# A change to a kernel

A Trainium2 kernel in raw Bass. Each change is traced through the code before it is run; then its result is given, and at the end why.

## The inputs

From the reference program:

~~~python
kernel_name = 'mk_seq_preln_d2_jaxref_r8_9fd5c4'
~~~

The reference program's inputs, by name, type and shape:

~~~text
L0_attn_hidden_states: float32 [1, 1024, 256]
L0_attn_w_qkv: float32 [256, 8192]
L0_attn_w_z: float32 [256, 4096]
L0_attn_w_b: float32 [256, 32]
L0_attn_w_a: float32 [256, 32]
L0_attn_conv_w: float32 [8192, 4]
L0_attn_dt_bias: float32 [32]
L0_attn_A_log: float32 [32]
L0_attn_norm_gamma: float32 [128]
L0_attn_w_out: float32 [4096, 256]
L0_ffn_W1: float32 [512, 256]
L0_ffn_b1: float32 [512]
L0_ffn_W2: float32 [512, 512]
L0_ffn_b2: float32 [512]
L0_ffn_W3: float32 [256, 512]
L0_ffn_b3: float32 [256]
L1_attn_Wq: float32 [256, 256]
L1_attn_bq: float32 [256]
L1_attn_Wk: float32 [256, 256]
L1_attn_bk: float32 [256]
L1_attn_Wv: float32 [256, 256]
L1_attn_bv: float32 [256]
L1_attn_Wo: float32 [256, 256]
L1_attn_bo: float32 [256]
L1_ffn_w_norm: float32 [256]
L1_ffn_w_router: float32 [256, 32]
L1_ffn_w_gate: float32 [32, 256, 176]
L1_ffn_w_up: float32 [32, 256, 176]
L1_ffn_w_down: float32 [32, 176, 256]
L1_ffn_sw_gate: float32 [256, 704]
L1_ffn_sw_up: float32 [256, 704]
L1_ffn_sw_down: float32 [704, 256]
L1_ffn_w_shared_gate: float32 [256, 1]
~~~

## The kernel

This version passes the check below. Parts that the changes do not touch are left out, as marked.

~~~python
from contextlib import ExitStack
import concourse.bass as bass
from concourse import mybir
ALU = mybir.AluOpType
ACT = mybir.ActivationFunctionType
AX_X = mybir.AxisListType.X
F32 = mybir.dt.float32
U32 = mybir.dt.uint32
P = 128
T = 1024
D = 256
KD = D // P
NT = T // P
# ... lines 14 to 28 left out
    def sem(self, name, stage=None):
        stage = stage or self.stage
        if self.outer:
            return self.outer.sem(name, stage)
        self.sems.append(self.stack.enter_context(self.nc.semaphore(f"{stage}_{name}")))
        return self.sems[-1]
# ... lines 35 to 46 left out
def layernorm_transposed(nc, a, x, hT, ident, eps, prefetch=None, rms_weight=None, weight_ready=None, xn=None, x_loaded=(), ident_loaded=None):
# ... lines 48 to 126 left out
HK = 16
HD = 2
C = NT
IT = C * HD
BLK = 32
NB = P // BLK
HALF = P // 2
G_, NGAM, GAM, TAIL, GAMC, BETA = range(6)
NQ = 6
STEPS = range(HK + 2)
INVERT = range(0, HK)
AHEAD = range(0, HK - 1)
SCAN = range(1, HK + 1)
FINISH = range(2, HK + 2)
class Uses:
    def __init__(self, sem, names, steps, before=0):
        self.sem, self.names = sem, names if callable(names) else (lambda h: names)
        self.steps, self.start = steps, {}
# ... lines 145 to 148 left out
    def base(self, h):
        return self.start[h]
    def done(self, h, name):
        return self.start[h] + list(self.names(h)).index(name) + 1
    def end(self, h):
        return self.start[h + 1]
    def ahead(self, h, name):
        return self.done(h, name) - 1
QUANTA = [(c, part) for c in range(C) for part in range(3) if (c, part) != (0, 0)]
NQUANTA = len(QUANTA)
def rows(text, n=NQUANTA):
    table = {int(k): names.split() for k, names in (line.split(":") for line in text.strip().splitlines())}
    return [table.get(k, []) for k in range(n)]
def banked(table):
    return [[(name.split("/")[0], int(name.split("/")[1])) for name in row] for row in table]
PE_PLAN = banked(rows("""
0: z0/0
# ... lines 166 to 172 stand in the diff
8: kk1/0
9: attn0/1
10: attn1/2
# ... lines 176 to 185 left out
21: out2/2
22: out3/1
# ... lines 188 to 194 stand in the diff
7: decay0/3 decay1/0 decay2/1 decay3/2 p6/-1 p7/-1
8: attn0/1
# ... lines 197 to 251 left out
ACT_SECOND = [[name for name in LATER if LATER[name] == k] + [name for name in row if name not in LATER] for k, row in enumerate(ACT_PLAN)]
ACT_LAST = rows("""
# ... lines 254 to 264 stand in the diff
8: tap10
9: tap11
10: tap12
11: scales attn0
# ... lines 269 to 275 left out
20: inverse0 out0
21: tap32 out1
# ... lines 278 to 286 stand in the diff
8: attn0
9: attn1
10: turn scales tap30 tap31 tap32
16: inverse0
17: inverse1
# ... lines 292 to 307 stand in the diff
    return {0: PE_FIRST, 1: PE_SECOND, HK + 1: PE_LAST}.get(h, PE_PLAN)
def bank_of(h, name):
    return next(b for row in plan(h) for n, b in row if n == name)
def bank_plan(h, bank):
    return [name for row in plan(h) for name, b in row if b == bank and belongs(h, name)]
def pe_row(h, k):
# ... lines 314 to 319 stand in the diff
    with ExitStack() as stack:
        a = Alloc(nc, stack, "gdn")
        first = {"w_in": a.sb("w_in", [P, KD, 4 * P]), "w_ba": a.sb("w_ba", [P, KD, 64]), "conv_w": a.sb("conv_w", [P, HK, 4, 4]),
                 "dt_bias": a.sb("dt_bias", [P, 32]), "A_log": a.sb("A_log", [P, 32]), "gamma": a.sb("gamma", [P, 1]),
                 "own_row": a.sb("own_row", [P, BLK // 2, BLK])}
        loaded = {n: a.sem(f"{n}_loaded") for n in list(first) + CONSTS}
        x_loaded = [a.sem(f"x{i}_loaded") for i in range(4)]
        tiles = NT // len(x_loaded)
        def load(sp, n):
            src = d[n][0] if n == "w_in" else d[n]
            sp.dma_start(first[n][:], src.to_broadcast([P, 32]) if n in ("dt_bias", "A_log") else src).then_inc(loaded[n], 16)
        def first_loads(sp):
            for i, s in enumerate(x_loaded):
                mine = slice(tiles * i, tiles * (i + 1))
# ... lines 334 to 347 left out
def heads(nc, outer, a, x, hT, consts, d, first, loaded, lend, bqk, s_attn):
    ident, upto = consts["ident"], consts["upto"]
    w_in, conv_w, gamma, own_row = (first[n] for n in ("w_in", "conv_w", "gamma", "own_row"))
    coef = a.sb("coef", [P, NQ, HK, IT])
# ... lines 352 to 355 left out
    w_z = a.sb("w_z", [P, KD, HD * P])
    w_o = a.sb("w_o", [P, HD, D])
    y = [a.sb(f"y{j}", [P, T]) for j in range(4)]
    kT = [a.sb(f"kT{i}", [P, T]) for i in range(3)]
    qT = [a.sb(f"qT{i}", [P, T]) for i in range(2)]
    k_tok = [a.sb(f"k_tok{i}", [P, C, P]) for i in range(2)]
# ... lines 362 to 365 left out
    q_root = [a.sb(f"q_root{i}", [P, C]) for i in range(2)]
# ... lines 367 to 386 left out
    X = a.sb("X", [P, HD, P])
    O1 = a.sb("O1", [P, HD, P])
    Dl = a.sb("Dl", [P, HD, P])
    Dt = a.sb("Dt", [P, HD, P])
# ... lines 391 to 397 left out
    fac = a.sb("fac", [P, IT])
    ogT = a.sb("ogT", [P, 2, NB, C, BLK])
# ... lines 400 to 406 stand in the diff
        ap, at, out = ap.rearrange("p a b -> p (a b)"), 0, []
        for n in sizes:
# ... lines 409 to 419 left out
    cum_rows = nc.dram_tensor("cum_dram", (2, HK * IT, P), F32, kind="Internal").ap()
# ... lines 421 to 430 left out
    bank = [a.psum([P, 4, P]) for i in range(4)]
    bank_a = a.psum([P, 4, P])
# ... lines 433 to 438 left out
    def per_head(sem, *names, before=0, steps=INVERT):
        return Uses(a.sem(sem), names, steps, before)
    full = [Uses(a.sem(f"bank{b}_full"), lambda h, b=b: bank_plan(h, b), STEPS) for b in range(4)]
# ... lines 442 to 449 stand in the diff
    pair_full = per_head("pair_full", "0", "1", "2", "3", before=4, steps=AHEAD)
    pair_base = per_head("pair_base_written", "0", "1", "2", "3", before=4, steps=AHEAD)
    conv_done = per_head("conv_tap_done", *[f"{j}{t}" for j in range(4) for t in range(3)], before=12, steps=AHEAD)
    w_in_ready = per_head("w_in_loaded", "w", steps=AHEAD)
    w_z_ready = per_head("w_z_loaded", "w", steps=SCAN)
    w_o_ready = per_head("w_o_loaded", "w", steps=FINISH)
    k_ready = per_head("keys_ready", "k", before=1, steps=AHEAD)
# ... lines 457 to 469 left out
    u_loaded = per_head("inverse_blocks_loaded", "0", "1", "2", "3")
    xh_ready = per_head("inverse_blocks_turned", "0", "2", "1")
    x10_ready = per_head("x10_written", "it")
    uf_ready = per_head("inverse_decayed", "0", "1")
    tail_dve = Uses(a.sem("tail_vector"), ["rqs", "rq2", "var0", "var", "fac"], FINISH)
# ... lines 475 to 485 stand in the diff
    gamma_in = per_head("output_weights_scaled", "it", steps=FINISH)
    stats, mv = a.sb("ln_stats", [P, NT, 6]), a.sb("ln_mv", [P, NT, 2])
    spread, root, rstd, shift = (a.sb(f"ln_{n}", [P, NT]) for n in ("spread", "root", "rstd", "shift"))
    ln = Uf[0][:].rearrange("p a b -> p (a b)").rearrange("p (t n) -> p t n", n=D)
    ln_bank = [bank_a, bank_b] + [pair[:, 512 * u:512 * u + 512].rearrange("p (a b) -> p a b", b=P) for u in range(2)]
# ... lines 491 to 502 left out
    s_out, s_sum = a.sem("mlp_out_ready"), a.sem("mlp_out_added")
    s_first_kk, s_first_kneg = (a.sem(n) for n in ("first_kk", "first_kneg"))
    def flat(ap):
        return ap.rearrange("p a b -> p (a b)")
    def wait(eng, use, value, times=1):
        if value > 0:
            eng.wait_ge(use.sem, value * times)
    with nc.Block() as block:
        @block.sync
        def _(sp):
# ... lines 513 to 519 left out
            def load_key_blocks(h):
                if h > 1:
                    sp.wait_ge(xd_stored.sem, xd_stored.base(h) * 16)
                sp.wait_ge(kd_stored.sem, kd_stored.end(h) * 16)
                for g in range(4):
                    sp.dma_start(A0[32 * g:32 * g + 32].rearrange("p i j -> p (i j)"),
                                 kd.rearrange("c b i j -> (c b) (i j)")).then_inc(blk_loaded.sem, 16)
            def gate_rows(h):
                for sign, rows in enumerate([row_to, row_from]):
                    src = cum_rows[sign, IT * h:IT * (h + 1)].rearrange("(g s) t -> g s t", g=4)
# ... lines 530 to 554 left out
            def key_block_stores(h):
                for name in ("kk0", "kk1"):
# ... lines 557 to 573 stand in the diff
                for b in range(NB):
                    src = v_s[h % 2][BLK * b:BLK * (b + 1)].rearrange("p q e c j -> p q (e c j)")
                    sp.dma_start(v_rows[:, :, b].rearrange("q i f -> i q f"), src).then_inc(vt_stored.sem, 16)
            def load_values(h):
                sp.wait_ge(vt_stored.sem, vt_stored.end(h) * 16)
                sp.dma_start(v_s[h % 2][:].rearrange("p a e c j -> p (a e c j)"),
                             v_rows.rearrange("q i a f -> (q i) (a f)")).then_inc(vt_loaded.sem, 16)
            def store_outputs(h, u):
                sp.wait_ge(ot_staged.sem, ot_staged.done(h, str(u)))
                wait(sp, ot_loaded[u], ot_loaded[u].base(h), 16)
                for b in range(NB):
                    src = ogT[BLK * b:BLK * (b + 1), u].rearrange("p a i j -> p a (i j)")
                    sp.dma_start(og_cols[u][:, :, b].rearrange("a i f -> i a f"), src).then_inc(ot_stored[u].sem, 16)
            def load_outputs(h, u):
# ... lines 588 to 642 stand in the diff
                        src = d["x"].rearrange("(t p) n -> p t n", p=P)[:, 2 * u:2 * u + 2]
                        sp.dma_start(x_in[u].rearrange("p (t n) -> p t n", n=D), src).then_inc(s_x_in, 16)
                    sp.wait_ge(a_free.sem, a_free.end(h))
                    sp.wait_ge(b_full.sem, b_full.end(h))
                    sp.wait_ge(uf_ready.sem, uf_ready.end(h))
                    sp.wait_ge(q_norm_ready.sem, q_norm_ready.end(h))
                    for n, tile in mlp_tiles.items():
                        src = d[f"mlp_{n}"]
# ... lines 651 to 655 left out
        def _(pe):
# ... lines 657 to 668 left out
            def norms(out, squares):
# ... lines 670 to 679 left out
            def scan_quantum(h, c, part):
                old, cs = (h - 1) % 2, slice(c * P, (c + 1) * P)
                if part == 0:
                    pe.wait_ge(a_free.sem, a_free.ahead(h, f"ks{c}"))
                    pe.matmul(flat(bank_a[:, 0:2]), kT[(h - 1) % 3][:, cs], flat(S[:]), start=True, stop=True).then_inc(a_full.sem, 1)
                    pe.wait_ge(b_free.sem, b_free.ahead(h, f"qs{c}"))
                    pe.matmul(flat(bank_b[:, 0:2]), qT[old][:, cs], flat(S[:]), start=True, stop=True).then_inc(b_full.sem, 1)
                elif part == 1:
                    if h == 1 and c == 0:
# ... lines 689 to 695 stand in the diff
                        rhs = X[:, e] if c else v_s[old][:, :, e, 0]
# ... lines 697 to 710 stand in the diff
                u = int(name[-1]) if name[-1].isdigit() else 0
                par = h % 2
                if name.startswith("p"):
                    if u == 0:
                        pe.wait_ge(w_in_ready.sem, w_in_ready.done(h, "w") * 16)
                    if h == 0 and u % 2 == 0:
                        pe.wait_ge(conv_done.sem, 3 if u == 0 else 12 if u == 2 else conv_done.done(0, f"{u // 2 - 2}2"))
                    elif u % 2 == 0:
                        pe.wait_ge(conv_done.sem, conv_done.ahead(h, f"{u // 2}0"))
# ... lines 720 to 727 stand in the diff
                    pe.wait_ge(k_ready.sem, k_ready.done(h, "k"))
                elif name == "norm_q":
                    pe.wait_ge(act_ready.sem, act_ready.done(h, "sq"))
                elif name == "decay0":
                    pe.wait_ge(s_rows[par], 32 * (h // 2 + 1))
                    for g in range(1, 4):
                        more = free[bank_of(h, f"decay{g}")]
                        wait(pe, more, more.ahead(h, f"decay{g}"))
# ... lines 736 to 753 left out
                    pe.wait_ge(x10_ready.sem, x10_ready.done(h, "it"))
# ... lines 755 to 770 left out
                elif name.startswith("kk"):
                    key_products(bank[b], u, kT[(h + 1) % 3]).then_inc(full[b].sem, 1)
                elif name == "decay0":
                    for s in range(4):
                        for g in range(4):
                            r, out = slice(32 * g, 32 * g + 2), bank[bank_of(h, f"decay{g}")]
                            ins = pe.matmul(out[:, s], row_from[par][r, s], row_to[par][r, s], start=True, stop=True)
                            if s == 3:
# ... lines 779 to 784 stand in the diff
                    ins.then_inc(full[b].sem, 1)
                elif name.startswith("out") and h <= HK:
                    f = slice(P * (u % 2), P * (u % 2) + P)
                    for e in range(HD):
                        ins = pe.matmul(flat(bank[b][:]), w_o[:, e, f], ogT[:, u // 2].rearrange("p q (c e) j -> p e c q j", e=HD)[:, e],
                                        start=e == 0, stop=e == HD - 1)
                    ins.then_inc(full[b].sem, 1)
# ... lines 792 to 939 left out
        def _(act):
# ... lines 941 to 943 left out
            def keys(h, taps):
                act.wait_ge(conv_done.sem, taps)
                act.activation(kT[h % 3][:], y[0][:], ACT.Silu).then_inc(k_ready.sem, 1)
            def key_norms(h):
                act.wait_ge(cb_step.sem, cb_step.done(h, "turned"))
                wait(act, k_root_ready, k_root_ready.base(h))
                for b in range(NB):
                    r = slice(BLK * b, BLK * (b + 1))
                    act.activation(k_norm[r], nd_t[r, b:BLK:NB], ACT.Copy).then_inc(k_norm_ready.sem, 1)
            def scan_quantum(h, c, part):
                if part == 0:
                    act.wait_ge(b_full.sem, b_full.done(h, f"qs{c}"))
                    for e in range(HD):
                        i = c * HD + e
# ... lines 958 to 968 stand in the diff
            def squares(h, c):
                act.wait_ge(og_ready.sem, og_ready.done(h, f"og{c}"))
                if c == 0 and h in FINISH:
                    act.wait_ge(tail_dve.sem, tail_dve.done(h, "var0"))
                for e in range(HD):
                    wait(act, sq_ready, sq_ready.ahead(h, f"sq{c}{e}"))
                    act.activation(junk[:], og[(h - 1) % 2][:, c * HD + e], ACT.Square,
                                   accum_out=ms[:, c * HD + e:c * HD + e + 1]).then_inc(sq_ready.sem, 1)
            def evacuate(h, name):
                par = h % 2
                u = int(name[-1]) if name[-1].isdigit() else 0
                if name.startswith("exp"):
                    b = bank_of(h, f"decay{u}")
                    act.wait_ge(free[b].sem, free[b].done(h, f"decay{u}"))
                    part = flat(Dm[:, 4 * u:4 * u + 4])
# ... lines 984 to 988 left out
                        act.wait_ge(full[b].sem, full[b].done(h, "norm_q"))
# ... lines 990 to 1109 left out
        def _(dve):
# ... lines 1111 to 1118 left out
            def scan_quantum(h, c, part):
                old, it = (h - 1) % 2, c * HD
                if part == 0:
                    dve.wait_ge(a_full.sem, a_full.done(h, f"ks{c}"))
                    if c == 1:
                        dve.wait_ge(v_scaled.sem, v_scaled.end(h - 1))
                    for e in range(HD):
                        out, src = (t[:, e].rearrange("p (a j) -> p a j", j=BLK) for t in (X, bank_a))
# ... lines 1127 to 1136 stand in the diff
                    elif c < C - 1:
                        dve.wait_ge(a_full.sem, a_full.done(h, f"su{c}"))
                        for e in range(HD):
                            ins = dve.scalar_tensor_tensor(S[:, e], S[:, e], coef[:, GAMC, h - 1, it + e:it + e + 1],
                                                           bank_a[:, e], ALU.mult, ALU.add)
                        ins.then_inc(a_free.sem, 1)
# ... lines 1143 to 1147 left out
                    mine = og[old][:, it:it + 2]
# ... lines 1149 to 1171 left out
            def decay_inverse(h, u):
                b = bank_of(h, f"u7_{u}")
                dve.wait_ge(free[b].sem, free[b].done(h, f"u7_{u}"))
                part = Uf[h % 2][:].rearrange("p (e c) i -> p e c i", e=HD)[:, :, 4 * u:4 * u + 4]
                mine = Dm[:].rearrange("p (c e) i -> p e c i", e=HD)[:, :, 4 * u:4 * u + 4]
                dve.tensor_tensor(part, part, mine, ALU.mult).then_inc(uf_ready.sem, 1)
            def norm_factors(h):
                dve.wait_ge(tail_pow.sem, tail_pow.done(h, "it"))
                dve.tensor_tensor(fac[:].rearrange("p (c e) -> p c e", e=HD), rs[:].rearrange("p (c e) -> p c e", e=HD),
                                  bc_last(rqs[:], HD), ALU.mult).then_inc(tail_dve.sem, 1)
# ... lines 1182 to 1192 stand in the diff
                    dve.transpose(v_s[par][:, :, u].rearrange("p q c j -> p c q j"), src).then_inc(vt_staged.sem, 1)
                    return
                if name.startswith("ot"):
                    dve.wait_ge(normed.sem, normed.done(h, str(2 * u + 1)))
                    src = og[par][:, C * u:C * (u + 1)].rearrange("p i (a j) -> p i a j", j=BLK)
                    dve.transpose(ogT[:, u].rearrange("p a i j -> p i a j"), src).then_inc(ot_staged.sem, 1)
# ... lines 1199 to 1212 left out
                if name == "scales":
                    block_scales(h + 1)
                    return
                if name.startswith("inverse"):
# ... lines 1217 to 1223 stand in the diff
                    wait(dve, q_root_ready, q_root_ready.base(h))
                    dve.tensor_scalar(q_norm[:], q_rows[:, :, 0], EPS, None, ALU.add).then_inc(q_norm_ready.sem, 1)
                elif name.startswith("out") and h == 2:
                    dve.wait_ge(full[b].sem, full[b].done(h, name))
                    dve.tensor_copy(sum_T[:, u % 2, 512 * (u // 2):512 * (u // 2) + 512], flat(bank[b][:])).then_inc(free[b].sem, 1)
                elif name.startswith("out"):
                    dve.wait_ge(full[b].sem, full[b].done(h, name))
# ... lines 1231 to 1235 left out
                elif name.startswith("attn"):
                    dve.wait_ge(full[b].sem, full[b].done(h, name))
                    dve.wait_ge(dm_ready.sem, dm_ready.done(h, str(2 * u + 1)))
                    for j in range(4):
                        it = 2 * (4 * u + j)
# ... lines 1241 to 1243 left out
                dve.wait_ge(q_root_ready.sem, q_root_ready.done(h - 2, "it"))
# ... lines 1245 to 1327 left out
            dve.wait_ge(tail_pow.sem, tail_pow.done(last, "it"))
# ... lines 1329 to 1362 left out
        def _(pool):
            def normalize(h, u):
                if u == 0:
                    pool.wait_ge(tail_dve.sem, tail_dve.done(h, "fac"))
                mine = og[h % 2][:, 4 * u:4 * u + 4]
                pool.tensor_tensor(mine, mine, bc_last(fac[:, 4 * u:4 * u + 4], P), ALU.mult).then_inc(normed.sem, 1)
# ... lines 1369 to 1404 left out
            pool.wait_ge(loaded["upto"], 16)
            pool.tensor_scalar(limit[:], upto[:], 1e30, -1e30, ALU.mult, ALU.add).then_inc(s_limit, 1)
# ... lines 1407 to 1425 stand in the diff
    return [lend[:, n * KD * D:(n + 1) * KD * D].rearrange("p (k n) -> p k n", k=KD) for n in range(4)]
def attention(nc, x, hT, consts, d, buf, sums, s_zeroed, s_sums, lend, bqk, s_attn, load_experts):
    ident = consts["ident"]
    with ExitStack() as stack:
# ... lines 1430 to 1459 left out
        bank = [score[0][:, 0:512], score[1][:, 0:512], flip[0][:].rearrange("p a b -> p (a b)"), mix[0][:]]
# ... lines 1461 to 1520 left out
        s_ftw, s_o, s_add = a.sem("featsT_written"), a.sem("out_ready"), a.sem("out_added")
        out_bank = [score[0][:, 0:512], score[0][:, 512:1024], score[1][:, 0:512], score[1][:, 512:1024]]
        with nc.Block() as block:
# ... lines 1524 to 1627 left out
            def _(dve):
# ... lines 1629 to 1660 left out
                dve.wait_ge(s_add, NT // 2)
        a.clear_sems()
E = 32
TOPK = 4
FE = 176
FH = FE // 2
FS = 704
# ... lines 1668 to 1674 stand in the diff
    ident = consts["ident"]
    with ExitStack() as stack:
# ... lines 1677 to 1682 left out
        rows = a.sb("rows", [P, NT, XW])
# ... lines 1684 to 1698 left out
        def prefetch(sp):
            for n in names:
                src = d[f"moe_{n}"]
# ... lines 1702 to 1713 left out
    before_, ones = consts["before"], a.sb("ones", [P, P])
# ... lines 1715 to 1739 left out
    s_gp, s_upp, s_silu, s_hsh, s_down, s_add = (a.sem(n) for n in ("gate_ready", "up_ready", "silu_written", "hidden_written",
                                                                 "down_ready", "shared_added"))
# ... lines 1742 to 1872 left out
UN = 4
UB = 6
def experts(nc, a, x, consts, w_gu, gu_loaded, spare, spare_loaded, sums, s_sums, out, be, wd, s_be, s_wd, load_rows, load_down):
    ident = consts["ident"]
# ... lines 1877 to 1883 left out
    part = [a.sb(f"part{i}", [P, NT, D]) for i in range(SUMS)]
# ... lines 1885 to 1887 left out
    yb = [a.psum([P, 512]) for i in range(2)]
    s_tb, s_bt, s_gb, s_sg, s_hh = (a.sem(n) for n in ("rows_flipped", "rowsT_written", "hidden_ready", "silu_written", "hidden_written"))
# ... lines 1890 to 1897 stand in the diff
            for e in range(UN, E):
                ahead = e + UB - UN
                if ahead < E:
                    sp.wait_ge(s_ys, ahead - UB + 1)
                    sp.wait_ge(s_place, ahead - UB + 1)
# ... lines 1903 to 1919 stand in the diff
        @block.gpsimd
        def _(pool):
# ... lines 1922 to 1978 left out
        def _(dve):
# ... lines 1980 to 2003 left out
            for e in range(E + 1):
                if e + 2 < E:
                    rows_out(e + 2)
                if e + 1 < E:
                    hidden(e + 1)
# ... lines 2009 to 2023 stand in the diff
                act.wait_ge(s_gb, e + 1)
                if e >= UN:
# ... lines 2026 to 2038 left out
def program(nc, d, out, stages=4):
    with ExitStack() as stack:
# ... lines 2041 to 2045 left out
        sums = [nc.dram_tensor(f"expert_sum{i}", (T + P, D), F32, kind="Internal").ap() for i in range(SUMS)]
# ... lines 2047 to 2063 left out
        s_out = a.sem("out_written")
# ... lines 2065 to 2130 left out
~~~

## The check

Each version is built for the chip and then run in the instruction-level simulator with its race detector on. The run must end, and the outputs must be finite and agree with the reference within bounds. A version can fail by a data race, a semaphore race, a deadlock, NaN or inf, wrong values, a read of memory that it has not written, or a refusal by the build. The simulator fills memory that was never written with NaN and refuses most reads of bytes that still belong to an earlier tile. The race detector takes semaphore waits and drains, with what follows from them, as order. Queue order serves between TensorE's matmuls and transposes, except in the row-tile case below; on another engine it does not order a compute instruction's write after an earlier compute instruction's read, whatever the distance. It also counts as data races, when nothing orders them, two engines on one PSUM bank and 32-partition quadrant, reads included; two matmuls from different row tiles of one tiling mode into one bank and quadrant; and two Pool instructions in which different Q7 cores both read or both write the same 16 partitions, the cores being counted from each operand's start partition. A wait on an engine's compute instruction covers its earlier compute instructions. Most reads of SBUF or PSUM bytes last written under another tensor's name are refused, padding included.

## Change 1, to the kernel above

~~~diff
--- before.py
+++ after.py
@@ -166,7 +166,7 @@
 1: p0/-1
 2: norm_q/0 p1/-1
 3: z1/3
-4: z2/2
+4: z2/2 k0/1 k1/0
 5: decay0/3 decay1/0 decay2/1 decay3/2
 6: p2/-1
 7: kk0/3 p3/-1
@@ -188,7 +188,8 @@
 """))
 PE_FIRST = banked(rows("""
 1: p0/-1 p1/-1
-2: norm_q/0
+2: norm_q/0 k0/1
+3: k1/2
 4: p2/-1 p3/-1
 5: kk0/3 p4/-1 p5/-1
 6: kk1/0
@@ -254,11 +255,10 @@
 0: gamma flip0 flip1 flip2 flip3
 """)
 DVE_PLAN = rows("""
-0: kt
 1: variance
 2: norm_q
 3: tap00 tap01
-4: tap02
+4: tap02 k0 k1
 5: decay0 decay1 vt0
 6: decay2 decay3 vt1
 7: factors turn
@@ -278,9 +278,8 @@
 22: inverse1 out2 out3
 """)
 DVE_FIRST = rows("""
-0: kt
-2: norm_q tap00 tap01 tap02
-3: vt0
+2: norm_q k0 tap00 tap01 tap02
+3: k1 vt0
 4: vt1
 6: tap10 tap11 tap12
 7: decay0 decay1 decay2 decay3 tap20 tap21 tap22
@@ -292,16 +291,26 @@
 """)
 DVE_SECOND = [[name for name in row if name != "turn"] for row in DVE_PLAN]
 DVE_SECOND[13] = ["turn"] + DVE_SECOND[13]
+SP_FIRST = """values_out values_in products_out inverse_out products_in inverse_in gates w_in""".split()
+SP_PLAN = """inverse_out inverse_in values_out values_in products_out products_in
+outputs_out0 outputs_in0 w_z gates outputs_out1 outputs_in1 w_in w_o""".split()
+POOL_PLAN = """q_root pow norm0 norm1 norm2 norm3 scale solve""".split()
 def belongs(h, name):
     if name.startswith("z"):
         return h in SCAN
     if name.startswith("flip"):
         return h == HK + 1
+    if name in ("w_in", "gates"):
+        return h + 2 < HK
+    if name == "w_z":
+        return h in SCAN and h < HK
+    if name in ("pow", "norm0", "norm1", "norm2", "norm3", "w_o") or name.startswith("outputs"):
+        return h in FINISH and h <= HK
     if name.startswith(("out", "gamma")):
         return h in FINISH
     if name.startswith(("ot", "variance", "factors")):
         return h in FINISH and h <= HK
-    if name.startswith(("kk", "p", "base", "tap", "keys", "norms", "scales")):
+    if name.startswith(("kk", "p", "solve", "base", "tap", "keys", "norms", "scales")):
         return h in AHEAD
     return h in INVERT
 def plan(h):
@@ -314,6 +323,10 @@
     return [name for name, b in plan(h)[k] if belongs(h, name)]
 def act_row(h, k):
     return [name for name in {0: ACT_FIRST, 1: ACT_SECOND, HK + 1: ACT_LAST}.get(h, ACT_PLAN)[k] if belongs(h, name)]
+def sp_row(h):
+    return [name for name in (SP_PLAN if h else SP_FIRST) if belongs(h, name)]
+def pool_row(h):
+    return [name for name in POOL_PLAN if belongs(h, name)]
 def dve_row(h, k):
     return [name for name in {0: DVE_FIRST, 1: DVE_SECOND}.get(h, DVE_PLAN)[k] if belongs(h, name)]
 def gated_delta(nc, x, hT, consts, d, lend, bqk, s_attn):
@@ -400,7 +413,6 @@
     ogT_last = ogT[:].rearrange("p h q i j -> p (h q i j)").rearrange("p (a b) -> p a b", b=P)
     sum_T = x[:].rearrange("p a b -> p (a b)").rearrange("p (f t) -> p f t", f=KD)
     x_in = [y[u // 2][:, 512 * (u % 2):512 * (u % 2) + 512] for u in range(4)]
-    k_rows = nc.dram_tensor("keys_by_tokens", (BLK, NB * C, NB, BLK), F32, kind="Internal").ap()
     v_rows = nc.dram_tensor("values_by_tokens", (NB, BLK, NB, HD * C * BLK), F32, kind="Internal").ap()
     og_cols = [nc.dram_tensor(f"outputs_by_features{i}", (NB, BLK, NB, C * BLK), F32, kind="Internal").ap() for i in range(2)]
     def parts(ap, sizes):
@@ -442,8 +454,9 @@
     free = [Uses(a.sem(f"bank{b}_free"), lambda h, b=b: bank_plan(h, b), STEPS) for b in range(4)]
     a_names = ["tx0", "su0"] + [f"{n}{c}" for c in range(1, C) for n in ("ks", "tx", "su")][:-1]
     b_names = ["o0"] + [f"{n}{c}" for c in range(1, C) for n in ("qs", "o")]
-    a_full, a_free = per_head("scan_a_full", *a_names, steps=SCAN), per_head("scan_a_free", *a_names, steps=SCAN)
+    a_full, a_free = per_head("scan_a_full", *a_names, steps=SCAN), per_head("scan_a_free", *[n for n in a_names if n[:2] != "tx"], steps=SCAN)
     b_full, b_free = per_head("scan_b_full", *b_names, steps=SCAN), per_head("scan_b_free", *b_names, steps=SCAN)
+    dl_ready = per_head("delta_ready", *[f"dl{c}" for c in range(C)], steps=SCAN)
     dt_ready = per_head("dt_ready", *[f"dt{c}" for c in range(C - 1)], steps=SCAN)
     og_ready = per_head("og_ready", *[f"og{c}" for c in range(C)], steps=SCAN)
     sq_ready = per_head("squares_summed", *[f"sq{c}{e}" for c in range(C) for e in range(HD)], steps=SCAN)
@@ -475,11 +488,11 @@
     normed = Uses(a.sem("outputs_normalised"), ["0", "1", "2", "3"], FINISH)
     tail_pow = per_head("tail_pow", "it", steps=FINISH)
     s_const = a.sem("constants_ready")
-    kt_staged, vt_staged, ot_staged = (per_head(f"{n}_blocks_turned", *names, steps=steps) for n, names, steps in (
-        ("keys", ["it"], INVERT), ("values", ["0", "1"], INVERT), ("outputs", ["0", "1"], range(2, HK + 1))))
-    kt_stored, vt_stored = (per_head(f"{n}_blocks_stored", "0", "1", "2", "3") for n in ("keys", "values"))
+    vt_staged, ot_staged = (per_head(f"{n}_blocks_turned", *names, steps=steps) for n, names, steps in (
+        ("values", ["0", "1"], INVERT), ("outputs", ["0", "1"], range(2, HK + 1))))
+    vt_stored = per_head("values_blocks_stored", "0", "1", "2", "3")
     ot_stored = [per_head(f"outputs{u}_blocks_stored", "0", "1", "2", "3", steps=range(2, HK + 1)) for u in range(2)]
-    kt_loaded, vt_loaded = per_head("keys_by_tokens_loaded", "0", "1", "2", "3"), per_head("values_by_tokens_loaded", "it")
+    vt_loaded = per_head("values_by_tokens_loaded", "it")
     ot_loaded = [per_head(f"outputs{u}_loaded", "it", steps=range(2, HK + 1)) for u in range(2)]
     v_scaled = per_head("values_scaled", "it")
     s_x_in, s_sum_turned, s_x_summed = (a.sem(n) for n in ("x_loaded_again", "sum_turned", "x_summed"))
@@ -557,17 +570,6 @@
                     b = bank_of(h, name)
                     sp.wait_ge(free[b].sem, free[b].done(h, name))
                 store_key_blocks(h + 1)
-            def store_keys(h):
-                sp.wait_ge(kt_staged.sem, kt_staged.end(h))
-                wait(sp, kt_loaded, kt_loaded.base(h), 16)
-                for b in range(NB):
-                    src = flat(k_tok[h % 2][BLK * b:BLK * (b + 1)]).rearrange("p (n j) -> p n j", j=BLK)
-                    sp.dma_start(k_rows[:, :, b], src).then_inc(kt_stored.sem, 16)
-            def load_keys(h):
-                sp.wait_ge(kt_stored.sem, kt_stored.end(h) * 16)
-                for b in range(NB):
-                    sp.dma_start(flat(k_tok[h % 2][BLK * b:BLK * (b + 1)]),
-                                 k_rows[:, C * b:C * (b + 1)].rearrange("i c a j -> i (c a j)")).then_inc(kt_loaded.sem, 16)
             def store_values(h):
                 sp.wait_ge(vt_staged.sem, vt_staged.end(h))
                 wait(sp, vt_loaded, vt_loaded.base(h), 16)
@@ -588,55 +590,48 @@
                 sp.wait_ge(ot_stored[u].sem, ot_stored[u].end(h) * 16)
                 sp.dma_start(ogT[:, u].rearrange("p q i j -> p (q i j)"),
                              og_cols[u].rearrange("a i q f -> (a i) (q f)")).then_inc(ot_loaded[u].sem, 16)
-            store_keys(0)
-            load_keys(0)
-            store_values(0)
-            load_values(0)
-            key_block_stores(0)
-            for h in STEPS:
-                if h in INVERT and h:
-                    store_keys(h)
-                if h in INVERT:
+            def transfer(h, name):
+                if name == "values_out":
+                    store_values(h)
+                elif name == "values_in":
+                    load_values(h)
+                elif name == "inverse_out":
                     wait(sp, a_full, a_full.base(h))
                     sp.wait_ge(solve_step.sem, solve_step.end(h))
                     wait(sp, u_loaded, u_loaded.base(h), 16)
                     for s in range(2):
                         sp.dma_start(xd[:, :, :, s].rearrange("k b n i -> (k b) n i"), XT[64 * s:64 * s + 64]).then_inc(xd_stored.sem, 16)
-                    if h:
-                        load_keys(h)
-                    if h == 0:
-                        load_key_blocks(1)
+                elif name == "inverse_in":
                     sp.wait_ge(xd_stored.sem, xd_stored.end(h) * 16)
                     for b in range(NB):
                         r = slice(BLK * b, BLK * (b + 1))
                         sp.dma_start(Uf[h % 2][r, :, r], xd[:, b].rearrange("k n s i -> (n s) k i")).then_inc(u_loaded.sem, 16)
-                if h in INVERT and h:
-                    store_values(h)
-                    load_values(h)
-                if h in AHEAD and h:
+                elif name == "products_out":
                     key_block_stores(h)
+                elif name == "products_in":
                     load_key_blocks(h + 1)
-                if h in FINISH and h <= HK:
-                    store_outputs(h, 0)
-                    load_outputs(h, 0)
-                if h in SCAN and h < HK:
+                elif name.startswith("outputs_out"):
+                    store_outputs(h, int(name[-1]))
+                elif name.startswith("outputs_in"):
+                    load_outputs(h, int(name[-1]))
+                elif name == "w_z":
                     b = bank_of(h, "z3")
                     sp.wait_ge(full[b].sem, full[b].done(h, "z3"))
                     weights("w_z", w_z_ready, h, w_z)
-                if h + 2 < HK:
+                elif name == "gates":
                     b = bank_of(h, "decay3")
                     sp.wait_ge(full[b].sem, full[b].done(h, "decay3"))
                     gate_rows(h + 2)
-                if h in FINISH and h <= HK:
-                    store_outputs(h, 1)
-                    load_outputs(h, 1)
-                if h + 2 < HK:
+                elif name == "w_in":
                     sp.wait_ge(pair_full.sem, pair_full.done(h, "3"))
                     weights("w_in", w_in_ready, h + 2, w_in)
-                if h in FINISH and h <= HK:
+                elif name == "w_o":
                     b = bank_of(h, "out3")
                     sp.wait_ge(full[b].sem, full[b].done(h, "out3"))
                     weights("w_o", w_o_ready, h - 1, w_o)
+            for h in STEPS:
+                for name in sp_row(h):
+                    transfer(h, name)
                 if h == HK - 1:
                     sp.wait_ge(vt_staged.sem, vt_staged.end(h))
                     for u in range(4):
@@ -689,7 +684,7 @@
                         pe.wait_ge(conv_done.sem, conv_done.end(0))
                     if c % 4 == 0:
                         pe.wait_ge(uf_ready.sem, uf_ready.base(h) - 1 + c // 4)
-                    wait(pe, a_free, a_free.ahead(h, f"tx{c}"))
+                    wait(pe, a_free, a_free.done(h, f"ks{c}") if c else a_free.base(h))
                     if c == 0:
                         pe.wait_ge(v_scaled.sem, v_scaled.end(h - 1))
                     for e in range(HD):
@@ -697,14 +692,15 @@
                         ins = pe.matmul(bank_a[:, e], Uf[old][:, e * C + c], rhs, start=True, stop=True)
                     ins.then_inc(a_full.sem, 1)
                 else:
-                    pe.wait_ge(a_free.sem, a_free.done(h, f"tx{c}"))
+                    pe.wait_ge(dl_ready.sem, dl_ready.done(h, f"dl{c}"))
                     wait(pe, b_free, b_free.ahead(h, f"o{c}"))
                     for e in range(HD):
                         ins = pe.matmul(bank_b[:, e], At[old][:, c * HD + e], Dl[:, e], start=True, stop=True)
                     ins.then_inc(b_full.sem, 1)
                     if c < C - 1:
                         if c == 0:
-                            pe.wait_ge(kt_loaded.sem, kt_loaded.end(h - 1) * 16)
+                            done = free[bank_of(h - 1, "k1")]
+                            pe.wait_ge(done.sem, done.done(h - 1, "k1"))
                         pe.wait_ge(dt_ready.sem, dt_ready.done(h, f"dt{c}"))
                         pe.matmul(flat(bank_a[:, 0:2]), k_tok[old][:, c], flat(Dt[:]), start=True, stop=True).then_inc(a_full.sem, 1)
             def product(h, name):
@@ -720,8 +716,10 @@
                     project(u, pair_of(h, u // 2))
                     return
                 b = bank_of(h, name)
-                if h == 0 and name == "norm_q":
-                    pe.wait_ge(conv_done.sem, 9)
+                if h == 0 and name in ("norm_q", "k0", "k1"):
+                    pe.wait_ge(conv_done.sem, 12)
+                if name == "k0":
+                    pe.wait_ge(k_ready.sem, k_ready.base(h))
                 if name == "z0":
                     pe.wait_ge(w_z_ready.sem, w_z_ready.done(h, "w") * 16)
                 elif name == "kk0":
@@ -779,6 +777,10 @@
                                 ins.then_inc(full[bank_of(h, f"decay{g}")].sem, 1)
                 elif name.startswith("norm"):
                     norms(flat(bank[b][:]), y[1]).then_inc(full[b].sem, 1)
+                elif name in ("k0", "k1"):
+                    for j in range(4):
+                        ins = pe.transpose(bank[b][:, j], kT[h % 3][:, (4 * u + j) * P:(4 * u + j + 1) * P], ident[:])
+                    ins.then_inc(full[b].sem, 1)
                 elif name.startswith("flip"):
                     for i in range(4):
                         ins = pe.transpose(bank[b][:, i], og[par][:, 4 * u + i], ident[:])
@@ -958,11 +960,12 @@
                         ins = act.activation(O1[:, e], bank_b[:, e], ACT.Copy, scale=coef[:, GAM, h - 1, i:i + 1])
                     ins.then_inc(b_free.sem, 1)
                 elif part == 1:
+                    act.wait_ge(a_full.sem, a_full.done(h, f"tx{c}"))
+                    act.activation(flat(Dl[:]), flat(bank_a[:, 0:2]), ACT.Copy).then_inc(dl_ready.sem, 1)
                     if c < C - 1:
-                        act.wait_ge(a_free.sem, a_free.done(h, f"tx{c}"))
                         for e in range(HD):
                             i = c * HD + e
-                            ins = act.activation(Dt[:, e], Dl[:, e], ACT.Copy, scale=coef[:, TAIL, h - 1, i:i + 1])
+                            ins = act.activation(Dt[:, e], bank_a[:, e], ACT.Copy, scale=coef[:, TAIL, h - 1, i:i + 1])
                         ins.then_inc(dt_ready.sem, 1)
                 elif c > 0:
                     squares(h, c - 1)
@@ -1127,10 +1130,7 @@
                         ins = dve.scalar_tensor_tensor(out, src, coef[:, NGAM, h - 1, it + e:it + e + 1],
                                                        v_s[old][:, :, e, c], ALU.mult, ALU.add)
                     ins.then_inc(a_free.sem, 1)
-                elif part == 1:
-                    dve.wait_ge(a_full.sem, a_full.done(h, f"tx{c}"))
-                    dve.tensor_copy(Dl[:], bank_a[:, 0:2]).then_inc(a_free.sem, 1)
-                else:
+                elif part == 2:
                     if c == 0:
                         dve.wait_ge(a_full.sem, a_full.done(h, "su0"))
                         dve.tensor_copy(S[:], bank_a[:, 0:2]).then_inc(a_free.sem, 1)
@@ -1182,11 +1182,6 @@
             def evacuate(h, name):
                 par = h % 2
                 u = int(name[-1]) if name[-1].isdigit() else 0
-                if name == "kt":
-                    dve.wait_ge(k_ready.sem, k_ready.base(h))
-                    src = kT[h % 3][:].rearrange("p (c q j) -> p c q j", q=NB, j=BLK)
-                    dve.transpose(flat(k_tok[par][:]).rearrange("p (q c j) -> p c q j", q=NB, j=BLK), src).then_inc(kt_staged.sem, 1)
-                    return
                 if name.startswith("vt"):
                     dve.wait_ge(act_ready.sem, act_ready.done(h, f"v{u}"))
                     src = y[2 + u][:].rearrange("p (c q j) -> p c q j", q=NB, j=BLK)
@@ -1217,7 +1212,10 @@
                     decay_inverse(h, u)
                     return
                 b = bank_of(h, name)
-                if name == "norm_q":
+                if name in ("k0", "k1"):
+                    dve.wait_ge(full[b].sem, full[b].done(h, name))
+                    dve.tensor_copy(flat(k_tok[par][:, 4 * u:4 * u + 4]), flat(bank[b][:])).then_inc(free[b].sem, 1)
+                elif name == "norm_q":
                     dve.wait_ge(full[b].sem, full[b].done(h, name))
                     dve.transpose(flat(q_rows[:]), flat(bank[b][:])[:, 0:C * BLK]).then_inc(free[b].sem, 1)
                     dve.wait_ge(free[b].sem, free[b].done(h, name))
@@ -1407,19 +1405,22 @@
             pool.wait_ge(loaded["own_row"], 16)
             pool.wait_ge(s_const, 1)
             eliminate(0)
-            for h in STEPS:
-                if h in INVERT:
+            def compute(h, name):
+                if name == "q_root":
                     pool.wait_ge(q_norm_ready.sem, q_norm_ready.done(h, "it"))
                     pool.tensor_tensor(q_root[h % 2][:], q_norm[:], powers[:, C:2 * C], ALU.pow).then_inc(q_root_ready.sem, 1)
-                if h in FINISH and h <= HK:
+                elif name == "pow":
                     pool.wait_ge(tail_dve.sem, tail_dve.done(h, "var"))
                     pool.tensor_tensor(rs[:], var[:], minus_half[:], ALU.pow).then_inc(tail_pow.sem, 1)
-                    for u in range(4):
-                        normalize(h, u)
-                if h in INVERT:
+                elif name.startswith("norm"):
+                    normalize(h, int(name[-1]))
+                elif name == "scale":
                     scale_values(h)
-                if h in AHEAD:
+                elif name == "solve":
                     eliminate(h + 1)
+            for h in STEPS:
+                for name in pool_row(h):
+                    compute(h, name)
 NH = 4
 DH = D // NH
 def lent_weights(lend):
@@ -1668,7 +1669,7 @@
 CAP = 128
 SKIP = 8192.0
 XW = D + E + 1
-SUMS = 2
+SUMS = 3
 QUARTERS = 4
 SH = [(i * P, min(P, FS - i * P)) for i in range((FS + P - 1) // P)]
 def mixture(nc, x, hT, consts, d, w_gu, gu_loaded, buf, sums, s_zeroed, s_sums, out):
@@ -1890,8 +1891,11 @@
     s_ht, s_hht, s_yb, s_ys = (a.sem(n) for n in ("hidden_flipped", "hiddenT_written", "y_ready", "y_weighted"))
     s_summed = [a.sem(f"expert_added{i}") for i in range(SUMS)]
     s_empty, s_place = a.sem("empty_rows_found"), a.sem("places_ready")
-    s_part, s_add, s_out = [a.sem(f"part{i}_loaded") for i in range(2 + QUARTERS)], a.sem("part_added"), a.sem("out_written")
-    HALFT, QT = NT // 2, NT // QUARTERS
+    s_part, s_add, s_out = [a.sem(f"part{i}_loaded") for i in range(SUMS - 1 + QUARTERS)], a.sem("part_added"), a.sem("out_written")
+    QT = NT // QUARTERS
+    ending = [(E - SUMS + n) % SUMS for n in range(SUMS)]
+    def additions(i):
+        return len(range(i, E, SUMS))
     with nc.Block() as block:
         @block.sync
         def _(sp):
@@ -1903,17 +1907,17 @@
                     load_rows(sp, ahead)
                 sp.wait_ge(s_yb, e - UN + 1)
                 load_down(sp, e)
-            sp.wait_ge(s_summed[0], 16 * (E // SUMS))
-            for half in range(2):
-                rows = sums[0][half * HALFT * P:(half + 1) * HALFT * P].rearrange("(t p) n -> p t n", p=P)
-                sp.dma_start(part[0][:, half * HALFT:(half + 1) * HALFT], rows).then_inc(s_part[half], 16)
-            sp.wait_ge(s_summed[1], 16 * (E // SUMS))
+            for n, i in enumerate(ending[:-1]):
+                sp.wait_ge(s_summed[i], 16 * additions(i))
+                sp.dma_start(part[i][:], sums[i][0:T].rearrange("(t p) n -> p t n", p=P)).then_inc(s_part[n], 16)
+            last = ending[-1]
+            sp.wait_ge(s_summed[last], 16 * additions(last))
             for i in range(QUARTERS):
-                rows = sums[1][i * QT * P:(i + 1) * QT * P].rearrange("(t p) n -> p t n", p=P)
-                sp.dma_start(part[1][:, i * QT:(i + 1) * QT], rows).then_inc(s_part[2 + i], 16)
+                rows = sums[last][i * QT * P:(i + 1) * QT * P].rearrange("(t p) n -> p t n", p=P)
+                sp.dma_start(part[last][:, i * QT:(i + 1) * QT], rows).then_inc(s_part[SUMS - 1 + i], 16)
             o = out.rearrange("a (t p) n -> p (a t) n", p=P)
             for i in range(QUARTERS):
-                sp.wait_ge(s_add, 2 + i + 1)
+                sp.wait_ge(s_add, SUMS - 1 + i + 1)
                 mine = slice(i * QT, (i + 1) * QT)
                 sp.dma_start(o[:, mine], x[:, mine]).then_inc(s_out, 16)
             sp.wait_ge(s_out, 16 * QUARTERS)
@@ -2009,15 +2013,17 @@
                 if e >= 1:
                     places(e - 1)
                     y_out(e - 1)
-            for half in range(2):
-                mine = slice(half * HALFT, (half + 1) * HALFT)
-                dve.wait_ge(s_part[half], 16)
-                dve.tensor_tensor(x[:, mine], x[:, mine], part[0][:, mine], ALU.add).then_inc(s_add, 1)
+            for n, i in enumerate(ending[:-1]):
+                dve.wait_ge(s_part[n], 16)
+                if n:
+                    dve.wait_ge(s_add, n)
+                dve.tensor_tensor(x[:], x[:], part[i][:], ALU.add).then_inc(s_add, 1)
             for i in range(QUARTERS):
                 mine = slice(i * QT, (i + 1) * QT)
-                dve.wait_ge(s_part[2 + i], 16)
-                dve.wait_ge(s_add, i // 2 + 1)
-                dve.tensor_tensor(x[:, mine], x[:, mine], part[1][:, mine], ALU.add).then_inc(s_add, 1)
+                dve.wait_ge(s_part[SUMS - 1 + i], 16)
+                if i == 0:
+                    dve.wait_ge(s_add, SUMS - 1)
+                dve.tensor_tensor(x[:, mine], x[:, mine], part[ending[-1]][:, mine], ALU.add).then_inc(s_add, 1)
         @block.scalar
         def _(act):
             def silu(e):
~~~

### Trace

1. Hunks in order.
 - Plans: `k0`, `k1` enter PE_PLAN row 4 (banks 1, 0) and PE_FIRST rows 2 and 3 (banks 1, 2). `kt` leaves the DVE plans; `k0`, `k1` enter rows 4, or 2 and 3.
 - SP_FIRST, SP_PLAN, POOL_PLAN, `belongs`, `sp_row`, `pool_row`: SP and Pool become table-driven.
 - `k_rows` and the three kt semaphores go.
 - `a_free` loses the tx names; `dl_ready` is new, with 8 counts a head.
 - PE: new tx and o waits, the `k1` wait before su0, conv_done 12, transposes into banks.
 - ACT copies bank_a to Dl and scales Dt from bank_a. DVE loses the Dl copy and gains the k_tok copies.
 - Experts: SUMS 2 to 3, with loads and additions by `ending`.

2. Is the SP order kept? At h=0 SP_FIRST gives values, `products_out`, `inverse_out`, `products_in`, `inverse_in`, gates, w_in. The old code had `key_block_stores(0)` before the loop and `load_key_blocks(1)` between the xd stores and loads, so the order matches. At h=7 SP_PLAN repeats the old body without keys. At h=14, `h + 2 < HK` is 16<16, so no gates or w_in. At h=15, AHEAD excludes products. At h=16, outputs and w_o remain; `w_z` needs h<16. At h=17 nothing remains.

3. Prefix traps in `belongs`: `pow` meets its FINISH line before the "p" prefix; `products_*` falls to AHEAD as before; `scale` does not start with "scales"; `norm_q` is not in the norm0..3 list; `k0` does not start with "kk" and falls to INVERT. Pool order is q_root, pow, four norms, scale, solve, as before.

4. Is the transposed content the same? Old path: partition 32a+i of the 32×32 transposes held token 32q+i and feature 32a+j. The loads placed it at partition 32q+i, chunk c, feature 32a+j. The new `pe.transpose(bank[b][:, j], kT[h % 3][:, (4*u+j)*P : ...])` gives token by feature for chunks 0..3 and 4..7, and DVE copies to `k_tok[par][:, 4*u:4*u+4]`. These agree. Each bank receives 4×128 fp32 = 2 KiB, one bank. The Trainium skill allows TensorE transposes to PSUM and VectorE reads there.

5. Is kT ready? `k_ready` has before=1, so `k_ready.base(h)` is 1 at h=0 and 16 at h=15, the increment for that head's key. k1 follows k0 on PE. In step h, `keys` for the next head targets kT[(h+1)%3], not kT[h%3]. Head h's kT is read again by ks in step h+1, so its lifetime is not lengthened.

6. Banks, middle step: k0 in bank 1 follows out3/1 of the previous step, evacuated by DVE row 22. k1 in bank 0 follows norm_q, evacuated in DVE row 2. decay1/0 and decay2/1 in row 5 need DVE row 4. Could that cycle? DVE quantum 4 is (c=1, part 2) and needs su1, which PE issues at its quantum 4; k0 and k1 are issued before PE quantum 5. Either order of row and quantum leaves DVE supplied. The common wait on `free[b].ahead` for these names is in left-out lines, as is PE_SECOND.

7. Step 0: banks 0, 1, 2 may hold head 0's projections. The wait `conv_done.sem, 12` covers all of head 0's taps. The first tap of step 0 is count 13 and comes after k0 in DVE_FIRST row 2; no tap of that step is needed for 12.

8. k_tok readers: PE su0 of step h waits for `done.done(h - 1, "k1")` on free of that step's bank: bank 2 for h=1, bank 0 later. k0's copy is earlier on DVE, so it is covered. Rewrite: k_tok[h%2] was last read by su6 of step h-1; DVE waited for that a_full, and full of k0 is later still. This closes.

9. The removed kt waited for k_ready on DVE before tap00 wrote y[0]. Does tap00 in row 3 now race with ACT's Silu read? PE waits for k_ready at kk0 of step h-1, before p0 and p1 of step h feed pair_full, and the base and taps follow from that. For x_in at h=15, SP waits for `vt_staged.end(h)`; DVE vt0 in row 5 follows k0, whose full implies PE's k_ready wait. Both close on this path; step 0's prologue is left out.

10. Counts in bank_a: a_full has 22 names a head and a_free now 14 (su0..su6, ks1..ks7). DVE increments seven ks and seven su, which is 14. h=1: tx0 waits for base 0, skipped. c=1: `a_free.ahead(ks1)` is 1, after su0; tx1 waits for ks1 = 2. c=7: tx7 waits for 14. h=2: tx0 waits for base 14.

11. ACT now reads bank_a. su_c overwrites it after `dt_ready.done(dt{c})`, and the Dt activations come after the Dl copy. For c=7 there is no Dt; does tx0 of the next head overwrite during the Dl read? PE's o7 waited for `dl_ready.done(h, "dl7")` first. DVE reads of bank_a are kept from ACT's: tx_c waits for a_free ks_c, and su_c's a_full follows dt_ready. No bank conflict appears.

12. Dl and Dt rewrites: ACT at c+1 waits for a_full tx(c+1), a PE instruction later than o_c and su_c. At the next head, tx0 is later than o7. O1: PE qs(c+1) waits for b_free of o_c, which DVE gives on its final use. X: ks(c+1) follows tx_c on PE. v_s: DVE's ks7 read is ordered before its later rewrite through a_free 14, tx7, o7 and DVE's part 2.

13. `sp.wait_ge(a_free.sem, a_free.end(h))` now means only ks7, not the copy after tx7. Could an MLP weight land on Uf, X or Dl early? The next line waits for `b_full.end(h)`, that is o7, after tx7 on PE and after dl7 on ACT. It closes for those buffers; DVE row work between ks7 and the old copy, such as out0 in row 20, has its targets set partly in left-out lines.

14. Does ACT block? Its new wait at c=7 is on tx7, PE quantum 21, and PE waits for dl7 only at quantum 22. tx7 needs DVE ks7 at quantum 20. No cycle in the printed lines.

15. Experts: `ending` = 29%3, 30%3, 31%3 = 2, 0, 1. additions: 11 for 0, 11 for 1, 10 for 2. s_part has 3-1+4 = 6 entries, used 0, 1, then 2..5. DVE adds part[2] (s_add 1), waits for 1, adds part[0] (2), waits for 2, then four disjoint quarters of part[1] (3..6). SP stores wait for 3..6. Each part is loaded whole before it is read.

16. SUMS=3 also adds one [P, 8, 256] fp32 tile, 8 KiB a partition; the total cannot be formed. `s_summed` and the DRAM sums scale with SUMS. The zeroing of the third sum, the scatter's index and the reuse of its source buffer are in left-out lines. Semaphores, in the printed lines: kt drops three, dl_ready adds one, and s_summed adds one in another phase.

17. Weighing: no printed line yields a race, a cycle or a wrong count. The riskiest new access is ACT's Dl read of bank_a at c=7, closed by `pe.wait_ge(dl_ready.sem, dl_ready.done(h, f"dl{c}"))` before o7 and hence before the next tx0. Residual risk lies in the left-out uses of SUMS and in unseen ACT writes once ordered by the tx counts of a_free. The forecast is a pass.

Verdict before the run: it passes the check (chance of passing: 76 in 100).

### Result

The version passed the check.

## Why change 1 passed

A near version deadlocked:

~~~text
DeadlockException: Deadlock detected!
simulate(): machine quiescent with 17 timeline(s) still parked — deadlock:
  core 0 I-11778: parked on SemWait { wait: SyncWait { sync_type: semaphore, id: 153, ant_name: Some("heads_scan_a_full"), wait_mode: sem_ge_imm, wait_value: Some(332), wait_reg: None }, receive_overhead_ns: 7 }
  core 0 I-1219: parked on SemWait { wait: SyncWait { sync_type: semaphore, id: 193, ant_name: Some("heads_outputs_blocks_turned"), wait_mode: sem_ge_imm, wait_value: Some(29), wait_reg: None }, receive_overhead_ns: 0 }
[cut]
~~~

From that version to this one (the hunks that bear on the fault; 11 others are left out):

~~~diff
--- before.py
+++ after.py
@@ -293,6 +292,6 @@
 DVE_SECOND = [[name for name in row if name != "turn"] for row in DVE_PLAN]
 DVE_SECOND[13] = ["turn"] + DVE_SECOND[13]
-SP_FIRST = """keys_out keys_in values_out values_in products_out inverse_out products_in inverse_in gates w_in""".split()
-SP_PLAN = """keys_out inverse_out keys_in inverse_in values_out values_in products_out products_in
+SP_FIRST = """values_out values_in products_out inverse_out products_in inverse_in gates w_in""".split()
+SP_PLAN = """inverse_out inverse_in values_out values_in products_out products_in
 outputs_out0 outputs_in0 w_z gates outputs_out1 outputs_in1 w_in w_o""".split()
 POOL_PLAN = """q_root pow norm0 norm1 norm2 norm3 scale solve""".split()
@@ -605,9 +592,5 @@
                              og_cols[u].rearrange("a i q f -> (a i) (q f)")).then_inc(ot_loaded[u].sem, 16)
             def transfer(h, name):
-                if name == "keys_out":
-                    store_keys(h)
-                elif name == "keys_in":
-                    load_keys(h)
-                elif name == "values_out":
+                if name == "values_out":
                     store_values(h)
                 elif name == "values_in":
@@ -717,5 +700,6 @@
                     if c < C - 1:
                         if c == 0:
-                            pe.wait_ge(kt_loaded.sem, kt_loaded.end(h - 1) * 16)
+                            done = free[bank_of(h - 1, "k1")]
+                            pe.wait_ge(done.sem, done.done(h - 1, "k1"))
                         pe.wait_ge(dt_ready.sem, dt_ready.done(h, f"dt{c}"))
                         pe.matmul(flat(bank_a[:, 0:2]), k_tok[old][:, c], flat(Dt[:]), start=True, stop=True).then_inc(a_full.sem, 1)
~~~

The easiest place to break was a name that `belongs` puts in the wrong range of steps.

The near version listed `keys_out` and `keys_in` in SP_PLAN. The line with `"tap", "keys", "norms", "scales"` returns `h in AHEAD`, which is 0 to 14. The replaced code ran the key transfers for all of INVERT, 0 to 15. So the transfers of step 15 vanished, and `kt_loaded` stopped at 15·4·16 = 960. At h=16, before su0, PE waits for `kt_loaded.end(h - 1) * 16`, which is 16·4·16 = 1024.

The message fits. `scan_a_full` at 332 is 15·22 + 2, su0 of step 16. `heads_outputs_blocks_turned` at 29 is 2·14 + 1, output 0 of step 16. SP had therefore passed step 15, and DVE lacked su0. PE's own parked wait is not among the printed lines, but the missing 64 follows from the code.

In this version `k0` and `k1` match none of the restricted prefixes (`"kk"` is not `"k0"`) and fall to `return h in INVERT`, so step 15 transposes and copies the last keys. PE then waits for `done.done(h - 1, "k1")`, which DVE's copy increments. The remaining transfers keep their old ranges: values and inverse in INVERT, products in AHEAD, outputs in FINISH up to HK. The deciding rule comes from the code: a `wait_ge` needs increments that add up to at least its value.

The trace in hindsight. The forecast was right. Step 3, the prefix check with `k0` falling to INVERT, decided it, together with step 8, where su0's wait is met by the k1 copy. One sentence of step 15 is too broad: part[1] is not loaded whole before it is read, since each of its quarters is added once its own `s_part` entry reaches 16; no race follows, because each addition reads only its own quarter. Recounted: 22 `a_full` and 14 `a_free` names a head, 11, 11 and 10 additions, and 6 `s_part` entries. Step 6 rested on the left-out common bank wait and PE_SECOND, step 7 on where the prologue's projections lie, step 12 on the left-out final use of O1, and step 16 on the left-out uses of SUMS and an unformed space total. The pass settles these for the build and the simulator. A run on the chip is not run.

To carry over. When inline conditions are replaced by a table of names filtered by prefix, evaluate the filter for every new name at the first and last step, and compare the increments that remain with the largest value any engine waits for.
